# A change to a kernel

A Trainium2 kernel in raw Bass. Each change is traced through the code before it is run; then its result is given, and at the end why.

## The inputs

From the reference program:

~~~python
kernel_name = 'mk_xattn_ffn_d1_seqx_r8_0ee34e'
~~~

The reference program's inputs, by name, type and shape:

~~~text
x: float32 [16, 256, 128]
ctx_1024: float32 [16, 64, 128]
mask_1x1xSxS2_if1: int32 [1, 1, 256, 64]
L0_xattn_Wq: float32 [128, 128]
L0_xattn_Wk: float32 [128, 128]
L0_xattn_Wv: float32 [128, 128]
L0_xattn_Wo: float32 [128, 128]
L0_ffn_centroids: float32 [8, 128]
L0_ffn_routing_bias: float32 [8]
L0_ffn_Wfc_r: float32 [8, 512, 128]
L0_ffn_Wproj_r: float32 [8, 128, 512]
L0_ffn_Wfc_sh: float32 [2, 512, 128]
L0_ffn_Wproj_sh: float32 [2, 128, 512]
~~~

## The kernel

This version passes the check below. Parts that the changes do not touch are left out, as marked.

~~~python
import numpy as np
from contextlib import ExitStack
import concourse.bass as bass
from concourse import mybir
F32 = mybir.dt.float32
F16 = mybir.dt.float16
I32 = mybir.dt.int32
BF16 = mybir.dt.bfloat16
ALU = mybir.AluOpType
ACT = mybir.ActivationFunctionType
AX_X = mybir.AxisListType.X
AX_XY = mybir.AxisListType.XY
P = 128
D = 128
B, S, SK = 16, 256, 64
H, DK = 16, 8
HH = H // 2
PAIRS = B // 2
TILES = B * S // P
TP = TILES // PAIRS
UNITS = 2 * PAIRS
EXPERTS, SHARED = 8, 2
NE = EXPERTS + SHARED
F = 4 * D
FC = F // P
EPS = 1e-5
W_SCALE = 64.0
REGION = B * S + 2 * P
GT = 2 * P
MAX_TILES = (2 * B * S + EXPERTS * (GT - 1)) // GT
ROW = 2 * D + 2
NG = 8
ROUNDS, REST = divmod(MAX_TILES, NG)
QUAD = 4
GRP = 32
NGRP = P // GRP
LATE = PAIRS // 2
PORTIONS = ((0, TILES - 2 * TP), (TILES - 2 * TP, TILES))
WEIGHT_PARTS = ((0, 4), (4, 6), (6, NE), (0, 6), (6, NE))
LOW_UNITS = (3, 5, 6, 7)
WEIGHT_UNITS = ((), ((3, 0),), ((3, 1),), ((3, 2),), ((3, 3),), ((3, 4), (3, 5)), ((4, 0), (4, 1)), ((4, 2), (4, 3)))
LN2_STEPS = 5
QUARTER = 4
BASICS, BUILT = 6, 23
PAD_PARTS = 4 * QUARTER
SKIP = 1 << 20
NBANK = 8
BANK = 512
def xattn_moe_kernel(nc, x, ctx_t, wq_t, wk_t, wv_t, wo_t, cent_t, rbias, wfc_t, wproj_t, out, gathered, results):
    with ExitStack() as stack:
        def sb(name, shape, dt=F32):
            return stack.enter_context(nc.sbuf_tensor(name, shape, dt))
        def sem(name):
            return stack.enter_context(nc.semaphore(name))
        X = sb("X", [P, PAIRS, 2, 2, D])
# ... lines 56 to 65 left out
        V = sb("V", [P, PAIRS, D])
        kRep = sb("kRep", [P, PAIRS, HH, SK], F16)
        kPad = sb("kPad", [P, 2, 2, HH, 2, SK], F16)
        vPad = [sb(f"vPad{j}", [P, 2, HH * (GRP + DK)]) for j in range(2)]
        qRep = sb("qRep", [P, PAIRS, HH, S], F16)
        xn = sb("xn", [P, 2, TP, D])
# ... lines 72 to 86 left out
        Z = sb("Z", [P, 2, P])
        rZ = sb("rZ", [P, 2, P])
        E = sb("E", [P, 4, HH, P, 2])
# ... lines 90 to 97 left out
        before = sb("before", [P, P], BF16)
# ... lines 99 to 107 left out
        table = sb("table", [P, 2, -(-MAX_TILES // QUAD) * QUAD], I32)
        kPad_flat = kPad[:].rearrange("p j o g b s -> p (j o g b s)")
        padding = kPad_flat[:, 0:2 * ROW].rearrange("p (s r) -> p s r", s=2)
        x2_flat = x2[:].rearrange("p l t -> p (l t)")
# ... lines 112 to 120 left out
        NR = 12
        rt = E_flat[:, 0:NR * TILES * EXPERTS].rearrange("p (n t e) -> p n t e", n=NR, t=TILES)
        hid = sb("hid", [P, FC, BANK])
        q_rows = nc.dram_tensor("q_rows", (PAIRS, 2, P, 2 * S), F16, kind="Internal").ap()
# ... lines 125 to 129 left out
        wqP = xs_flat[:, 0:2 * D].bitcast(F32)
        wq, wk, wv = (xs_flat[:, 4 * D + 2 * D * i:6 * D + 2 * D * i].bitcast(F32)
                      for i in range(3))
        row_of = [q_flat[:, a * HH * S:(a + 1) * HH * S] for a in range(PAIRS)]
        ks = row_of[4].rearrange("p (l h n) -> p l h n", l=2, h=2)
        qs = row_of[7].rearrange("p (j l n) -> p j l n", j=2, l=2)
        gH, gL = (x.rearrange("p j c n -> p j (c n)")[:, :, 0:FC * GT].rearrange("p j (c n) -> p j c n", c=FC)
                  for x in (hidH, hidL))
        select = row_of[5][:, 0:2 * QUARTER * P].rearrange("p (l g m) -> p l g m", l=2, g=QUARTER)
        raw_w = [E_flat[:, 6144:8192].rearrange("p (e n) -> p e n", n=F),
                 row_of[6].bitcast(F32).rearrange("p (e n) -> p e n", n=F),
                 hid[:],
                 xs_flat[:, 10 * D:10 * D + 6 * 2 * F].bitcast(F32).rearrange("p (e n) -> p e n", n=F),
                 x2_flat[:, 0:4 * 2 * F].bitcast(F32).rearrange("p (e n) -> p e n", n=F)]
        high_w, low_w = ([w[:, lo:hi] for w, (lo, hi) in zip(ws, WEIGHT_PARTS)] for ws in (
            (wfcH, wfcH, wfcH, wprojH, wprojH), (wfcL, wfcL, wfcL, wprojL, wprojL)))
        iota8 = sb("iota8", [P, EXPERTS])
        banks = stack.enter_context(nc.psum_tensor("banks", [P, NBANK, BANK], F32))
        k_ps = [banks[:, i, :] for i in (0, 1)]
        v_ps = [banks[:, i, :] for i in (4, 5)]
        spread_ps = [[banks[:, 2 * i:2 * i + 2, :] for i in sides] for sides in ((1, 3), (0, 1))]
        t_ps = [banks[:, i, :] for i in (4, 5)]
        q_ps = [banks[:, i, :] for i in (6, 7)]
        t_in = [t_ps[0], t_ps[1], t_ps[0], t_ps[1]] + 4 * [banks[:, 6, :]]
        q_in = [q_ps[0], q_ps[1], q_ps[0], q_ps[1]] + 4 * [banks[:, 7, :]]
        scores = banks[:, 0:4, :]
        o_ps = banks[:, 4, :]
        y_ps = banks[:, 5, :]
        t2_ps = banks[:, 6:8, :]
        r_ps = banks[:, 6, :]
        rank_ps, tot_ps = (banks[:, 6, i * 256:i * 256 + 256].rearrange("p (e t) -> p e t", e=EXPERTS)
                           for i in (0, 1))
        up_ps = [banks[:, i, :] for i in (0, 1, 2, 3)]
        dn_ps = [banks[:, i, :] for i in (4, 5)]
        g_ps = [banks[:, i, 0:BANK // 2].bitcast(F16).rearrange("p (l q) -> p l q", l=2) for i in (6, 7)]
        ctx_loaded, wq_loaded, wo_loaded = sem("ctx_loaded"), sem("wq_loaded"), sem("wo_loaded")
        x_loaded = [sem(f"x_loaded{q}") for q in range(4)]
        weights_loaded, small_loaded = [sem(f"weights_loaded{i}") for i in range(5)], sem("small_loaded")
        masks = sem("masks")
        k_ready, v_ready = sem("k_ready"), sem("v_ready")
        khi_ready, klo_ready, V_ready = sem("khi_ready"), sem("klo_ready"), sem("V_ready")
        select_ready, wqP_ready, inv_step = sem("select_ready"), sem("wqP_ready"), sem("inv_step")
        spread, spread_out = ([sem(f"{n}{i}") for i in range(2)] for n in ("spread", "spread_out"))
        q_stored = [sem(f"q_stored{j}") for j in range(2)]
        q_loaded = [sem(f"q_loaded{a}") for a in range(PAIRS)]
        qhi_ready, qlo_ready = sem("qhi_ready"), sem("qlo_ready")
        high_ready, low_ready = ([sem(f"{n}_ready{i}") for i in range(5)] for n in ("high", "low"))
        weight_scaled, raw_scaled = sem("weight_scaled"), [sem(f"raw_scaled{i}") for i in (3, 4)]
        ln_step = sem("ln_step")
        mv_ready, sd_ready, rstd_ready = sem("mv_ready"), sem("sd_ready"), sem("rstd_ready")
        xn_ready, xn1_ready, t_ready, xnT_ready, q_ready = (
            sem(n) for n in ("xn_ready", "xn1_ready", "t_ready", "xnT_ready", "q_ready"))
        kPad_loaded, vPad_ready = [sem(f"kPad_loaded{j}") for j in range(2)], sem("vPad_ready")
        raw_ready, max_ready, s_ready = sem("raw_ready"), sem("max_ready"), sem("s_ready")
        exp_done, z_ready, rz_ready, attn_ready = (
            sem(n) for n in ("exp_done", "z_ready", "rz_ready", "attn_ready"))
        o_ready, oT_ready, y_ready, x_added = (sem(n) for n in ("o_ready", "oT_ready", "y_ready", "x_added"))
        xn2_ready, x2_added, t2_ready, hi_ready, lo_ready, x2_ready = (
            sem(n) for n in ("xn2_ready", "x2_added", "t2_ready", "hi_ready", "lo_ready", "x2_ready"))
        ln2_step, seed_ready, newton_step, rstd2_ready = (
            sem(n) for n in ("ln2_step", "seed_ready", "newton_step", "rstd2_ready"))
        route_ready, rstep, rneed, rexp = (sem(n) for n in ("route_ready", "rstep", "rneed", "rexp"))
        up_ready, h_ready, dn_ready, acc_done = (
            sem(n) for n in ("up_ready", "h_ready", "dn_ready", "acc_done"))
        late_ready, late_added = sem("late_ready"), sem("late_added")
        h32_ready, hlo_ready, gh32_ready, ghlo_ready = (
            sem(n) for n in ("h32_ready", "hlo_ready", "gh32_ready", "ghlo_ready"))
        member_ready, rank_ready, slot_ready, token2_ready, table_ready = (
            sem(n) for n in ("member_ready", "rank_ready", "slot_ready", "token2_ready", "table_ready"))
        scattered = [sem(f"scattered{i}") for i in range(2)]
        padding_ready, padded = sem("padding_ready"), sem("padded")
        xg_loaded = [sem(f"xg_loaded{i}") for i in range(NG)]
        gT_ready, xgT_ready, gup_ready, gh_ready, gdn_ready, yg_ready = (
            sem(n) for n in ("gT_ready", "xgT_ready", "gup_ready", "gh_ready", "gdn_ready", "yg_ready"))
        yg_stored = [sem(f"yg_stored{i}") for i in range(NG)]
        yk_loaded = [sem(f"yk_loaded{i}") for i in range(PAIRS)]
        own_waits = sem("own_waits")
        gate_ready, gated = sem("gate_ready"), sem("gated")
        combined, combined_half = sem("combined"), sem("combined_half")
        stored = sem("stored")
        block = stack.enter_context(nc.Block())
        @block.sync
        def _(sp):
            sp.dma_start(ctxT, ctx_t).then_inc(ctx_loaded, 16)
            sp.dma_start(wk, wk_t).then_inc(ctx_loaded, 16)
            sp.dma_start(wv, wv_t).then_inc(ctx_loaded, 16)
            xv = x.rearrange("(q t p c) d -> q p t (c d)", q=4, p=P, c=2)
            Xv = X[:].rearrange("p (q a) b c d -> p q (a b) (c d)", q=4)
            for q in range(4):
                sp.dma_start(Xv[:, q], xv[q]).then_inc(x_loaded[q], 16)
                if q == 0:
                    sp.dma_start(wq, wq_t).then_inc(wq_loaded, 16)
            def load_weights(i):
                lo, hi = WEIGHT_PARTS[i]
                sp.dma_start(raw_w[i], (wfc_t, wproj_t)[i // 3][:, lo:hi]).then_inc(weights_loaded[i], 16)
            for part in range(3):
                load_weights(part)
            ov = out.rearrange("(a b p c) d -> p a b (c d)", a=PAIRS, p=P, c=2)
            Xo = X[:].rearrange("p a b c d -> p a b (c d)")
            sp.wait_ge(masks, BASICS)
            for b in range(2):
                for half in range(2):
                    for j in range(NGRP):
                        sp.dma_start(wo[GRP * j + 2 * DK * b:GRP * j + 2 * DK * (b + 1), b, half, :],
                                     wo_t[64 * half + 2 * DK * j:64 * half + 2 * DK * (j + 1), :]).then_inc(wo_loaded, 16)
            def pad_k(pair, lo=0, hi=PAD_PARTS):
                j = pair % 2
                if pair > 1:
                    sp.wait_ge(raw_ready, 2 * pair - 2)
                for i in range(lo, hi):
                    r = slice(DK * i, DK * i + DK)
                    sp.dma_start(kPad[r, j, i % 2, :, i // 2 % 2], kRep[r, pair]).then_inc(kPad_loaded[j], 16)
            def store_q(n, j):
                sp.wait_ge(qlo_ready, 2 * n + j + 1)
                sp.dma_start(q_rows[2 * n + j].rearrange("l p n -> p l n"), qs[:, j]).then_inc(q_stored[j], 16)
            def load_q(n, j):
                pair = 2 * n + j
                sp.wait_ge(q_stored[j], 16 * n + 16)
                if pair == 6:
                    sp.wait_ge(low_ready[1], 2)
                if pair == 7:
                    sp.wait_ge(q_stored[0], 16 * n + 16)
                src = q_rows[pair].rearrange("l (r g) n -> (l r) (g n)", g=QUARTER)
                for i in range(2):
                    sp.dma_start(qRep[64 * i:64 * i + 64, pair].rearrange("p g q -> p (g q)"), src
                                 ).then_inc(q_loaded[pair], 16)
            sp.dma_start(cent[:], cent_t).then_inc(small_loaded, 16)
            sp.dma_start(bias8[:], rbias).then_inc(small_loaded, 16)
            sp.wait_ge(masks, BASICS + 2)
            for side in range(2):
                sp.wait_ge(spread_out[side], 2)
            pad_k(0, 0, 4)
            store_q(0, 0)
            pad_k(0, 4, 6)
            store_q(0, 1)
            pad_k(0, 6, 9)
            load_q(0, 0)
            pad_k(0, 9)
            load_q(0, 1)
            for part in range(3, 5):
                load_weights(part)
            pad_k(1)
            for j in range(2):
                store_q(1, j)
            for j in range(2):
                load_q(1, j)
            for n in range(2, PAIRS // 2):
                for j in range(2):
                    pad_k(2 * n + j - 2)
                    store_q(n, j)
                    load_q(n, j)
            for pair in range(PAIRS - 2, PAIRS):
                pad_k(pair)
            sp.wait_ge(padding_ready, 2)
            sp.wait_ge(table_ready, 1)
            for e in range(EXPERTS + 1):
                n = sp.value_load(counts[0:1, e:e + 1], min_val=0, max_val=B * S) if e < EXPERTS else 0
                rows = gathered[bass.ds(n + e * REGION, GT)]
                sp.dma_start(rows.rearrange("(s p) r -> p s r", p=P), padding).then_inc(padded, 16)
            sp.wait_ge(padded, 16 * (EXPERTS + 1))
            for portion, (lo, hi) in enumerate(PORTIONS):
                sp.wait_ge(scattered[portion], 16 * 2 * (hi - lo))
            def load_tile(j, k, n):
                if n is not None:
                    sp.wait_ge(yg_stored[k], 32 * n)
                    sp.sem_inc(own_waits, 1)
                row = sp.value_load(table[0:1, 1, bass.ds(j, 1)], min_val=0, max_val=EXPERTS * REGION)
                sp.dma_start(xg[:, k], gathered[bass.ds(row, GT)].rearrange("(s p) r -> p s r", p=P)
                             ).then_inc(xg_loaded[k], 16)
            for k in range(NG):
                load_tile(k, k, None)
            with sp.Fori(1, ROUNDS) as n:
                for k in range(NG):
                    load_tile(NG * n + k, k, n)
            for k in range(REST):
                load_tile(NG * ROUNDS + k, k, ROUNDS)
            for k in range(NG):
                sp.wait_ge(yg_stored[k], 32 * (ROUNDS + (k < REST)))
            rv = results.rearrange("(a p n) d -> a p (n d)", a=PAIRS, p=P)
            for a in range(PAIRS):
                sp.dma_start(yk[:, a].rearrange("p k t d -> p (k t d)"), rv[a]).then_inc(yk_loaded[a], 16)
            for a in range(PAIRS):
                sp.wait_ge(combined, a + 1)
                sp.dma_start(ov[:, a], Xo[:, a]).then_inc(stored, 16)
            sp.wait_ge(stored, 16 * PAIRS)
        @block.gpsimd
        def _(pool):
            g = nc.gpsimd
            built = [0]
            def then(ins):
                built[0] += 1
                ins.then_inc(masks, 1)
                pool.wait_ge(masks, built[0])
            then(g.memset(ident[:], 0.0))
            then(g.affine_select(out=ident[:], in_=ident[:], compare_op=ALU.not_equal, fill=1.0, base=0,
                                 pattern=[[-1, P]], channel_multiplier=1))
            then(g.memset(eps[:], EPS))
            then(g.memset(zero[:], 0.0))
            then(g.memset(wo[:], 0.0))
            then(g.memset(negI[:], 0.0))
            assert built[0] == BASICS, built
            then(g.affine_select(out=negI[:], in_=negI[:], compare_op=ALU.not_equal, fill=-1.0, base=0,
                                 pattern=[[-1, P]], channel_multiplier=1))
            then(g.memset(kPad_flat, 0.0))
            for i, value in enumerate((1.5, 1.0)):
                then(g.memset(consts[:, i], value))
            for j in range(2):
                then(g.memset(vPad[j][:], 0.0))
            then(g.memset(consts[:, 2], W_SCALE))
            then(g.iota(iota8[:], [[-1, EXPERTS]], base=EXPERTS, channel_multiplier=0,
                        allow_small_or_imprecise_dtypes=True))
            then(g.memset(ident16[:], 0.0))
            then(g.affine_select(out=ident16[:], in_=ident16[:], compare_op=ALU.not_equal, fill=1.0, base=0,
                                 pattern=[[-1, P]], channel_multiplier=1))
            then(g.memset(ones16[:], 1.0))
            then(g.affine_select(out=before[:], in_=ones16[:], compare_op=ALU.is_gt, fill=0.0, base=0,
                                 pattern=[[1, P]], channel_multiplier=-1))
            then(g.memset(newrow[:], 1.0))
            then(g.memset(newrow[:, :, 0:1], 0.0))
            then(g.iota(region[:], [[REGION, EXPERTS], [0, TILES]], base=0, channel_multiplier=0,
                        allow_small_or_imprecise_dtypes=True))
            then(g.iota(tile_no[:], [[1, MAX_TILES], [0, EXPERTS]], base=0, channel_multiplier=0,
                        allow_small_or_imprecise_dtypes=True))
            then(g.iota(token[:].rearrange("p k (a t) -> p k a t", t=TP), [[TP, 2], [2 * TP * P, PAIRS], [1, TP]], base=0,
                        channel_multiplier=2 * TP))
            assert built[0] == BUILT, built
            def scaled(part, e):
                w = raw_w[part][:, e]
                g.tensor_tensor(w, w, consts[:, 2, 0:1].broadcast_to([P, F]), ALU.mult).then_inc(weight_scaled, 1)
            def low_part(part, e):
                if part < 3:
                    pool.wait_ge(weight_scaled, WEIGHT_PARTS[part][0] + e + 1 - WEIGHT_PARTS[1][0])
                else:
                    pool.wait_ge(raw_scaled[part - 3], e + 1)
                pool.wait_ge(high_ready[part], e + 1)
                g.tensor_tensor(low_w[part][:, e], raw_w[part][:, e], high_w[part][:, e], ALU.subtract
                                ).then_inc(low_ready[part], 1)
            for part in (1, 2):
                pool.wait_ge(weights_loaded[part], 16)
                for e in range(raw_w[part].shape[1]):
                    scaled(part, e)
            for part in (1, 2):
                for e in range(raw_w[part].shape[1]):
                    low_part(part, e)
            def normalise(k, u):
                pool.wait_ge(rz_ready, u + 1)
                for half in range(2):
                    heads = E[:, k, half * HH // 2:half * HH // 2 + HH // 2]
                    g.tensor_tensor(heads, heads, rZ[:, k % 2, :].unsqueeze(1).unsqueeze(3).broadcast_to([P, HH // 2, P, 2]),
                                    ALU.mult).then_inc(attn_ready, 1)
            def inverse_deviation(n):
                pool.wait_ge(seed_ready, n + 1)
                y, z = rstd2[:], newton[:]
                ops = [(z, y, y, ALU.mult), (z, z, half_var[:], ALU.mult), (z, z, consts[:, 0], ALU.add),
                       (y, y, z, ALU.mult)] * 3
                ops += [(rstd2p1[:], y, consts[:, 1], ALU.add), (shift2[:], y, neg_mean[:], ALU.mult)]
                for i, (o, a, b, op) in enumerate(ops):
                    if i == len(ops) - 2 and n:
                        pool.wait_ge(x2_added, 2 * n)
                    ins = g.tensor_tensor(o, a, b, op)
                    if i < len(ops) - 1:
                        ins.then_inc(newton_step, 1)
                        pool.wait_ge(newton_step, n * (len(ops) - 1) + i + 1)
                    else:
                        ins.then_inc(rstd2_ready, 1)
            def ffn_inputs(pair, j):
                tiles = bass.ds(pair * TP, TP)
                pool.wait_ge(hi_ready, pair + 1)
                g.tensor_tensor(xs[:, tiles, D:2 * D], xn[:, j], xs[:, tiles, 0:D], ALU.subtract
                                ).then_inc(lo_ready, 1)
            def four_units(n):
                for k in range(4):
                    normalise(k, 4 * n + k)
                    if k == 0 and n > 1:
                        ffn_inputs(2 * n - 3, 1)
                    if n < 2:
                        for part, e in WEIGHT_UNITS[4 * n + k]:
                            low_part(part, e)
                    if k == 1 and n:
                        inverse_deviation(n - 1)
                if 0 < n < PAIRS // 2 - 1:
                    ffn_inputs(2 * n - 2, 0)
            for n in range(PAIRS // 2):
                four_units(n)
            def add_norm(pair, j):
                xv = X[:, pair].rearrange("p b c d -> p (b c) d")
                g.tensor_tensor(xv, xv, xn[:, j], ALU.add).then_inc(late_added, 1)
            for j in range(2):
                pool.wait_ge(hi_ready, LATE + j + 1)
                add_norm(LATE + j, j)
            pool.wait_ge(raw_ready, UNITS)
            g.memset(padding, 0.0).then_inc(padding_ready, 1)
            pool.wait_ge(padding_ready, 1)
            g.iota(padding[:, :, 2 * D:ROW].bitcast(I32), [[0, 2], [0, 1]], base=SKIP, channel_multiplier=0
                   ).then_inc(padding_ready, 1)
            for portion, (lo, hi) in enumerate(PORTIONS):
                for k in range(2):
                    if k == 0:
                        pool.wait_ge(slot_ready, portion + 1)
                    else:
                        if portion:
                            for j in range(2):
                                pool.wait_ge(late_ready, 3 + j)
                                add_norm(PAIRS - 2 + j, j)
                        pool.wait_ge(token2_ready, portion + 1)
                    for i in range(lo, hi):
                        g.indirect_dma_start(
                            out=gathered, out_offset=bass.IndirectOffsetOnAxis(ap=slot[:, k, i:i + 1], axis=0),
                            in_=xs[:, i, :], in_offset=None, bounds_check=EXPERTS * REGION - 1,
                            oob_is_err=False).then_inc(scattered[portion], 16)
            def results_out(i, k):
                pool.wait_ge(yg_ready, i + 1)
                pool.sem_inc(own_waits, 1)
                for h in range(2):
                    g.indirect_dma_start(
                        out=results,
                        out_offset=bass.IndirectOffsetOnAxis(ap=xg[:, k, h, 2 * D:ROW].bitcast(I32), axis=0),
                        in_=yg[:, k, h, :], in_offset=None, bounds_check=2 * B * S - 1,
                        oob_is_err=False).then_inc(yg_stored[k], 16)
            with pool.Fori(0, ROUNDS) as n:
                for k in range(NG):
                    results_out(NG * n + k, k)
            for k in range(REST):
                results_out(NG * ROUNDS + k, k)
        @block.scalar
        def _(act):
            s = nc.scalar
            act.wait_ge(masks, BASICS)
            s.activation(tables[:, 0:1], eps[:], ACT.Sqrt, bias=eps[:])
            for half in range(2):
                act.wait_ge(k_ready, half + 1)
                s.activation(ks[:, 0, half], k_ps[half], ACT.Copy).then_inc(khi_ready, 1)
            def deviation(q):
                tiles = slice(2 * TP * q, 2 * TP * q + 2 * TP)
                act.wait_ge(mv_ready, q + 1)
                s.activation(sd[:, tiles], mv[:, tiles, 1], ACT.Sqrt, bias=eps[:]).then_inc(sd_ready, 1)
            def highs(part, lo, hi):
                if part == 0:
                    act.wait_ge(weights_loaded[0], 16)
                for e in range(lo, hi):
                    if part:
                        act.wait_ge(weight_scaled, WEIGHT_PARTS[part][0] + e + 1 - WEIGHT_PARTS[1][0])
                    s.activation(high_w[part][:, e], raw_w[part][:, e], ACT.Copy, scale=1.0 if part else W_SCALE
                                 ).then_inc(high_ready[part], 1)
            def high_and_scaled(part, e):
                if e == 0:
                    act.wait_ge(weights_loaded[part], 16)
                w = raw_w[part][:, e]
                s.activation(high_w[part][:, e], w, ACT.Copy, scale=W_SCALE).then_inc(high_ready[part], 1)
                s.activation(w, w, ACT.Copy, scale=W_SCALE).then_inc(raw_scaled[part - 3], 1)
            def spread_k_out(half):
                act.wait_ge(spread[0], half + 1)
                s.activation(kRep[:, :, half * QUARTER:half * QUARTER + 2].rearrange("p a g s -> p g a s"),
                             spread_ps[half][0].rearrange("p g (a s) -> p g a s", s=SK), ACT.Copy).then_inc(spread_out[0], 1)
            def first_norm(pair):
                act.wait_ge(rstd_ready, pair // 2 + 1)
                if pair > 1:
                    act.wait_ge(t_ready, pair - 1)
                j = pair % 2
                for i in range(TP):
                    at = slice(pair * TP + i, pair * TP + i + 1)
                    last = s.activation(xn[:, j, i], X[:, pair, i // 2, i % 2, :], ACT.Identity,
                                        bias=shift[:, at], scale=rstd[:, at])
                last.then_inc((xn_ready, xn1_ready)[j], 1)
            def copy_xnT(pair):
                act.wait_ge(t_ready, pair + 1)
                s.activation(xnT[:, pair % 2], t_in[pair], ACT.Copy).then_inc(xnT_ready, 1)
            def high_q(pair):
                act.wait_ge(q_ready, pair + 1)
                if pair > 1:
                    act.wait_ge(q_stored[pair % 2], 16 * (pair // 2))
                s.activation(qs[:, pair % 2, 0], q_in[pair], ACT.Copy).then_inc(qhi_ready, 1)
            def spread_v(j, pair):
                for b in range(2):
                    r = slice(64 * b, 64 * b + 64)
                    dst = vPad[j][r].rearrange("p a (h s) -> p a h s", s=GRP + DK)[:, :, :, 2 * DK * b:2 * DK * b + DK]
                    src = V[r, pair, :].rearrange("p (a h d) -> p a h d", a=2, d=DK)
                    last = s.activation(dst, src, ACT.Copy)
                last.then_inc(vPad_ready, 1)
            spread_k_out(0)
            deviation(0)
            first_norm(1)
            spread_k_out(1)
            for pair in range(2):
                copy_xnT(pair)
            for pair in range(2):
                high_q(pair)
            highs(0, 0, 4)
            deviation(1)
            for pair in range(2, 4):
                first_norm(pair)
            deviation(2)
            for pair in range(2, 4):
                copy_xnT(pair)
            deviation(3)
            highs(1, 0, 2)
            for pair in range(2, 4):
                high_q(pair)
            s.activation(tables[:, 1:2], eps[:], ACT.Exp)
            act.wait_ge(masks, BUILT)
            def prologue_rest(u):
                if u == 0:
                    for i in range(2):
                        act.wait_ge(v_ready, i + 1)
                        s.activation(V[:, 4 * i:4 * i + 4], v_ps[i], ACT.Copy).then_inc(V_ready, 1)
                    act.wait_ge(V_ready, 2)
                    spread_v(0, 0)
                    first_norm(4)
                    highs(2, 0, 2)
                if u == 1:
                    copy_xnT(4)
                    spread_v(1, 1)
                    highs(2, 2, 4)
                if u == 2:
                    high_q(4)
                    first_norm(5)
                if u == 3:
                    copy_xnT(5)
                    first_norm(6)
                if u == 4:
                    high_q(5)
                    copy_xnT(6)
                    first_norm(7)
                if u == 5:
                    high_q(6)
                    copy_xnT(7)
                if u == 6:
                    high_q(7)
                for part, e in WEIGHT_UNITS[u]:
                    high_and_scaled(part, e)
            def copy_o(u, k):
                act.wait_ge(o_ready, u + 1)
                s.activation(oT[:, k % 2], o_ps[:, 0:2 * P], ACT.Copy).then_inc(oT_ready, 1)
            def exps(u, k, again):
                if again:
                    act.wait_ge(o_ready, u - 3)
                for i in range(2):
                    act.wait_ge(s_ready, 2 * u + i + 1)
                    s.activation(E[:, k, 4 * i:4 * i + 4].rearrange("p g q o -> p g o q"),
                                 scores[:, 2 * i:2 * i + 2].rearrange("p b (g o q) -> p (b g) o q", o=2, q=P), ACT.Exp,
                                 scale=DK ** -0.5).then_inc(exp_done, 1)
            def second_norm(n, j, again):
                pair = 2 * n + j
                act.wait_ge(rstd2_ready, n + 1)
                if again:
                    act.wait_ge(lo_ready, pair - 1)
                for i in range(TP):
                    at = slice(j * TP + i, j * TP + i + 1)
                    last = s.activation(xn[:, j, i], X[:, pair, i // 2, i % 2, :], ACT.Identity,
                                        bias=shift2[:, at], scale=rstd2[:, at])
                last.then_inc(xn2_ready, 1)
                act.wait_ge(xn2_ready, pair + 1)
                s.activation(xs[:, bass.ds(pair * TP, TP), 0:D], xn[:, j], ACT.Copy).then_inc(hi_ready, 1)
            def add_norm(n, j):
                pair = 2 * n + j
                act.wait_ge(xn2_ready, pair + 1)
                for i in range(TP):
                    xv = X[:, pair, i // 2, i % 2, :]
                    at = slice(j * TP + i, j * TP + i + 1)
                    last = s.activation(xv, xv, ACT.Identity, bias=shift2[:, at], scale=rstd2p1[:, at])
                last.then_inc(x2_added, 1)
            def copy_x2(pair):
                act.wait_ge(t2_ready, pair + 1)
                s.activation(x2[:, :, bass.ds(pair * BANK, BANK)], t2_ps, ACT.Copy).then_inc(x2_ready, 1)
            def four_units(n, first=False, second=False, third=False, last=False):
                for k in range(4):
                    u = 4 * n + k
                    if first and k == 3:
                        act.wait_ge(low_ready[0], 4)
                    exps(u, k, not first)
                    if not (first and k < 2):
                        if not first:
                            act.wait_ge(y_ready, u - 3)
                        copy_o(u - 2, k)
                    if first or second:
                        prologue_rest(u)
                    if k == 0 and not (first or second):
                        second_norm(n - 2, 1, not third)
                    if k == 1 and not first:
                        spread_v(1, 2 * n + 1)
                    if k in (1, 2) and not (first or second):
                        add_norm(n - 2, k - 1)
                        if third and k == 1:
                            act.wait_ge(low_ready[4], 4)
                        copy_x2(2 * n - 5 + k)
                    if k == 3 and not last:
                        spread_v(0, 2 * n + 2)
                if second:
                    act.wait_ge(low_ready[3], 6)
                if not first:
                    second_norm(n - 1, 0, not second)
            four_units(0, first=True)
            four_units(1, second=True)
            four_units(2, third=True)
            four_units(3, last=True)
            second_norm(PAIRS // 2 - 2, 1, True)
            def gelus(i, e, again, x2_pair=None):
                if again:
                    act.wait_ge(dn_ready, i - 1)
                for c in range(FC):
                    if c == FC - 1 and x2_pair:
                        copy_x2(x2_pair)
                    act.wait_ge(up_ready, i * FC + c + 1)
                    if again or e:
                        act.wait_ge(hlo_ready, i * FC + c - 3)
                    s.activation(hid[:, c], up_ps[c], ACT.Gelu, scale=1.0 / W_SCALE).then_inc(h32_ready, 1)
                    s.activation(hidH[:, e, c], up_ps[c], ACT.Gelu, scale=1.0 / W_SCALE).then_inc(h_ready, 1)
            def sigmoid_exps(portion):
                lo, hi = PORTIONS[portion]
                act.wait_ge(rneed, 2 * portion + 2)
                s.activation(rt[:, 1:3, lo:hi], rt[:, 1:3, lo:hi], ACT.Exp, scale=-1.0).then_inc(rexp, 1)
            act.wait_ge(y_ready, UNITS - 3)
            copy_o(UNITS - 2, 0)
            for pair in (LATE, LATE + 1):
                copy_x2(pair)
            sigmoid_exps(0)
            act.wait_ge(y_ready, UNITS - 2)
            copy_o(UNITS - 1, 1)
            for i in range(2):
                gelus(i, i, False)
            for i in range(2):
                gelus(2 + i, i, True, x2_pair=PAIRS - 2 + i)
            gelus(4, 0, True)
# ... lines 653 to 661 left out
            def routed_gelus(i, j, again):
                if again:
                    act.wait_ge(gdn_ready, i - 1)
                for c in range(2):
                    act.wait_ge(gup_ready, 2 * i + c + 1)
                    if again:
                        act.wait_ge(ghlo_ready, 2 * i + c - 3)
                    s.activation(hid[:, 2 * j + c], up_ps[2 * j + c], ACT.Gelu, scale=1.0 / W_SCALE
                                 ).then_inc(gh32_ready, 1)
                    s.activation(gH[:, j, 2 * c:2 * c + 2], up_ps[2 * j + c].rearrange("p (c q) -> p c q", c=2),
                                 ACT.Gelu, scale=1.0 / W_SCALE).then_inc(gh_ready, 1)
# ... lines 673 to 690 left out
        def _(dve):
            v = nc.vector
            v.memset(select, 0.0).then_inc(select_ready, 1)
            dve.wait_ge(select_ready, 1)
            dve.wait_ge(masks, BASICS)
            groups = ident[:].rearrange("p (b g x) -> p g b x", b=2, g=QUARTER)
            for low in range(2):
# ... lines 698 to 701 left out
            def first_stats(q):
                dve.wait_ge(x_loaded[q], 16)
                own = range(8 * q, 8 * q + 8)
                for i in own:
                    last = v.bn_stats(stats1[:, i, :], X[:, i // 4, i // 2 % 2, i % 2, :])
                last.then_inc(ln_step, 1)
                dve.wait_ge(ln_step, q + 1)
                for i in own:
                    last = v.bn_aggr(mv[:, i, :], stats1[:, i, :])
                last.then_inc(mv_ready, 1)
            def inverse(i):
                tiles = slice(2 * TP * i, 2 * TP * i + 2 * TP)
                dve.wait_ge(sd_ready, i + 1)
                v.reciprocal(rstd[:, tiles], sd[:, tiles]).then_inc(inv_step, 1)
                dve.wait_ge(inv_step, i + 1)
                v.scalar_tensor_tensor(shift[:, tiles], mv[:, tiles, 0], -1.0, rstd[:, tiles], ALU.mult, ALU.mult
                                       ).then_inc(rstd_ready, 1)
            def first_norm():
                for i in range(TP):
                    last = v.tensor_scalar(xn[:, 0, i], X[:, 0, i // 2, i % 2, :], mv[:, i:i + 1, 0],
                                           rstd[:, i:i + 1], ALU.subtract, ALU.mult)
                last.then_inc(xn_ready, 1)
            def lows(part, lo, hi):
                for e in range(lo, hi):
                    dve.wait_ge(high_ready[part], e + 1)
                    v.scalar_tensor_tensor(low_w[part][:, e], raw_w[part][:, e], W_SCALE, high_w[part][:, e],
                                           ALU.mult, ALU.subtract).then_inc(low_ready[part], 1)
            def low_q(pair):
                dve.wait_ge(qhi_ready, pair + 1)
                v.tensor_tensor(qs[:, pair % 2, 1], q_in[pair], qs[:, pair % 2, 0], ALU.subtract).then_inc(qlo_ready, 1)
            def low_k(half):
                dve.wait_ge(khi_ready, half + 1)
                v.tensor_tensor(ks[:, 1, half], k_ps[half], ks[:, 0, half], ALU.subtract).then_inc(klo_ready, 1)
            def spread_k_out(half):
                dve.wait_ge(spread[1], half + 1)
                v.tensor_copy(kRep[:, :, half * QUARTER + 2:half * QUARTER + 4].rearrange("p a g s -> p g a s"),
                              spread_ps[half][1].rearrange("p g (a s) -> p g a s", s=SK)).then_inc(spread_out[1], 1)
            low_k(0)
            first_stats(0)
# ... lines 741 to 758 left out
            def pair_stats(n, j):
                step = LN2_STEPS * n + 2 * j
                own = range(j * TP, j * TP + TP)
                dve.wait_ge(x_added, 4 * n + 2 * j + 2)
                for i in own:
                    last = v.bn_stats(stats[:, i, :], X[:, 2 * n + j, i // 2 % 2, i % 2, :])
                last.then_inc(ln2_step, 1)
                dve.wait_ge(ln2_step, step + 1)
                dve.sem_inc(own_waits, 1)
                for i in own:
                    last = v.bn_aggr(mv2[:, i, :], stats[:, i, :])
                last.then_inc(ln2_step, 1)
            def deviation_seed(n, again):
                if again:
                    dve.wait_ge(xn2_ready, 2 * n)
                    dve.sem_inc(own_waits, 1)
                dve.wait_ge(ln2_step, LN2_STEPS * n + 4)
                v.tensor_scalar(var2[:], mv2[:, :, 1], EPS, None, ALU.add).then_inc(ln2_step, 1)
                dve.wait_ge(ln2_step, LN2_STEPS * n + 5)
                v.tensor_scalar(half_var[:], var2[:], -0.5, None, ALU.mult)
                v.tensor_scalar(neg_mean[:], mv2[:, :, 0], -1.0, None, ALU.mult)
                v.tensor_scalar(rstd2[:].bitcast(I32), var2[:].bitcast(I32), -0.5, float(0x5f3759df),
                                ALU.mult, ALU.add).then_inc(seed_ready, 1)
            def max_heads(u, k):
                dve.wait_ge(raw_ready, u + 1)
                v.tensor_reduce(Mx[:, k % 2, :], scores.rearrange("p b (h q) -> p q (b h)", q=P),
                                AX_X, ALU.max).then_inc(max_ready, 1)
            def sum_heads(u, k):
                dve.wait_ge(exp_done, 2 * u + 2)
                v.tensor_reduce(Z[:, k % 2, :], E[:, k].rearrange("p g q o -> p q g o"), AX_XY,
                                ALU.add).then_inc(z_ready, 1)
                dve.wait_ge(z_ready, u + 1)
                v.reciprocal(rZ[:, k % 2, :], Z[:, k % 2, :]).then_inc(rz_ready, 1)
            def add_attention(u, qh, pair):
                dve.wait_ge(y_ready, u + 1)
                v.tensor_tensor(X[:, pair, :, qh, :], X[:, pair, :, qh, :],
                                y_ps[:, 0:2 * D].rearrange("p (b d) -> p b d", b=2), ALU.add).then_inc(x_added, 1)
            def split_centroids():
                dve.wait_ge(small_loaded, 32)
                v.tensor_copy(centH[:], cent[:]).then_inc(rstep, 1)
                dve.wait_ge(rstep, 1)
                v.tensor_tensor(centL[:], cent[:], centH[:], ALU.subtract).then_inc(rstep, 1)
# ... lines 801 to 826 left out
            def late_low(pair, j):
                tiles = slice(pair * TP, pair * TP + TP)
                v.tensor_tensor(xs[:, tiles, D:2 * D], xn[:, j], xs[:, tiles, 0:D], ALU.subtract
                                ).then_inc(late_ready, 1)
# ... lines 831 to 835 left out
            def add_shared(pair, j):
                if pair < LATE:
                    dve.wait_ge(x2_added, pair + 1)
                else:
                    dve.wait_ge(late_added, pair - LATE + 1)
                dve.wait_ge(dn_ready, SHARED * pair + SHARED)
                xv = X[:, pair].rearrange("p b c d -> p (b c d)")
                v.scalar_tensor_tensor(xv, dn_ps[j], 1.0 / W_SCALE, xv, ALU.mult, ALU.add).then_inc(acc_done, 1)
            def low_hidden(i, c):
                dve.wait_ge(h_ready, i * FC + c + 1)
                dve.wait_ge(h32_ready, i * FC + c + 1)
                if i > 1:
                    dve.wait_ge(dn_ready, i - 1)
                v.tensor_tensor(hidL[:, i % 2, c], hid[:, c], hidH[:, i % 2, c], ALU.subtract
                                ).then_inc(hlo_ready, 1)
            steps = [2]
            def then(ins):
                steps[0] += 1
                ins.then_inc(rstep, 1)
                dve.wait_ge(rstep, steps[0])
            cum, tot = (rt[:, i].rearrange("p t e -> p (t e)").rearrange("p (e t) -> p e t", e=EXPERTS)
                        for i in (10, 11))
            def scores_in(portion):
                lo, hi = PORTIONS[portion]
                t, tok8 = slice(lo, hi), [P, hi - lo, EXPERTS]
                dve.wait_ge(route_ready, portion + 1)
                raw = r_ps[:, 0:(hi - lo) * EXPERTS].rearrange("p (t e) -> p t e", e=EXPERTS)
                then(v.tensor_copy(rt[:, 0, t], raw))
                v.tensor_copy(rt[:, 1, t], rt[:, 0, t]).then_inc(rneed, 1)
                v.tensor_tensor(rt[:, 2, t], rt[:, 0, t], bias8[:].unsqueeze(1).broadcast_to(tok8), ALU.add
                                ).then_inc(rneed, 1)
            def choose(portion, i=None):
                def low(c):
                    if i is not None:
                        low_hidden(i, c)
                lo, hi = PORTIONS[portion]
                t, tok8 = slice(lo, hi), [P, hi - lo, EXPERTS]
                def all8(x):
                    return x.unsqueeze(2).broadcast_to(tok8)
                def pick(scores_, slot, k):
                    then(v.tensor_reduce(r1[:, k, t], scores_, AX_X, ALU.max))
                    then(v.tensor_tensor(rt[:, slot, t], scores_, all8(r1[:, k, t]), ALU.is_equal))
                    then(v.tensor_tensor(rt[:, slot, t], rt[:, slot, t], iota8[:].unsqueeze(1).broadcast_to(tok8),
                                         ALU.mult))
                    then(v.tensor_reduce(r1[:, k + 1, t], rt[:, slot, t], AX_X, ALU.max))
                    then(v.tensor_tensor(rt[:, slot + 1, t], rt[:, slot, t], all8(r1[:, k + 1, t]), ALU.is_equal))
# ... lines 882 to 893 left out
            def place(portion, i):
                lo, hi = PORTIONS[portion]
                t = slice(lo, hi)
                dve.wait_ge(rank_ready, portion + 1)
                then(v.tensor_copy(tot[:, :, t], tot_ps[:, :, 0:hi - lo]))
# ... lines 899 to 915 left out
            def low_expert(i):
                for c in range(FC):
                    low_hidden(i, c)
                    if c == 1 and i % 2 == 0:
                        add_shared(i // 2 - 1, (i // 2 - 1) % 2)
            def second_rows(portion):
                lo, hi = PORTIONS[portion]
                dve.wait_ge(scattered[portion], 16 * (hi - lo))
                v.tensor_copy(xs[:, lo:hi, 2 * D:ROW].bitcast(I32), token[:, 1, lo:hi].unsqueeze(2)
                              ).then_inc(token2_ready, 1)
# ... lines 926 to 1017 left out
            def routed_copies(i, k, again):
                dve.wait_ge(gT_ready, i + 1)
                if again:
                    dve.wait_ge(gup_ready, 2 * i - 2)
                v.tensor_copy(xgT[:, k % 2], g_ps[k % 2]).then_inc(xgT_ready, 1)
            def results_out(i, k):
                dve.wait_ge(gdn_ready, i + 1)
                v.tensor_scalar(yg[:, k].rearrange("p s d -> p (s d)"), dn_ps[k % 2][:, 0:2 * D], 1.0 / W_SCALE, None,
                                ALU.mult).then_inc(yg_ready, 1)
            def routed_lows(i, j):
                for c in range(2):
                    dve.wait_ge(gh_ready, 2 * i + c + 1)
                    dve.wait_ge(gh32_ready, 2 * i + c + 1)
                    v.tensor_tensor(gL[:, j, 2 * c:2 * c + 2], hid[:, 2 * j + c].rearrange("p (c q) -> p c q", c=2),
                                    gH[:, j, 2 * c:2 * c + 2], ALU.subtract).then_inc(ghlo_ready, 1)
# ... lines 1033 to 1064 left out
        def _(pe):
# ... lines 1066 to 1072 left out
            def spread_k(half):
                pe.wait_ge(klo_ready, half + 1)
                for side in range(2):
                    if half and side:
                        pe.wait_ge(spread_out[0], 1)
                    for g in range(2):
                        o = spread_ps[half][side][:, g, :]
                        t.matmul(o, select[:, 0, 2 * side + g], ks[:, 0, half], start=True, stop=False)
                        last = t.matmul(o, select[:, 1, 2 * side + g], ks[:, 1, half], start=False, stop=True)
                    last.then_inc(spread[side], 1)
            pe.wait_ge(select_ready, 2)
            for half in range(2):
                spread_k(half)
            def project_v():
                pe.wait_ge(xnT_ready, 4)
                for i in range(2):
                    for p in range(4):
                        last = t.matmul(v_ps[i][:, D * p:D * p + D], ctxT[:, 4 * i + p].rearrange("p b s -> p (b s)"), wv,
                                        start=True, stop=True)
                    last.then_inc(v_ready, 1)
            pe.wait_ge(masks, BASICS)
            pe.wait_ge(wqP_ready, 1)
            def transposes(pair):
                pe.wait_ge((xn_ready, xn1_ready)[pair % 2], pair // 2 + 1)
                if pair in (2, 3):
                    pe.wait_ge(xnT_ready, pair - 1)
                if pair == 4:
                    pe.wait_ge(qlo_ready, 3)
                if pair > 4:
                    pe.wait_ge(xnT_ready, pair)
                for i in range(TP):
                    last = t.transpose(t_in[pair][:, P * i:P * i + P], xn[:, pair % 2, i, :], ident[:])
                last.then_inc(t_ready, 1)
# ... lines 1106 to 1117 left out
            for pair in range(2):
                transposes(pair)
            pe.wait_ge(spread_out[1], 1)
            for pair in range(2):
                project_q(pair)
            for pair in range(2, 4):
                transposes(pair)
            for pair in range(2, 4):
                project_q(pair)
            pe.wait_ge(masks, BUILT)
            def prologue_rest(u):
                if u in (2, 4, 5, 6):
                    project_q(4 + (2, 4, 5, 6).index(u))
                if u in (1, 3, 4, 5):
                    transposes(4 + (1, 3, 4, 5).index(u))
            def raw_scores(u, k, pair, first):
                for i in range(4):
                    if not first and i % 2 == 0:
                        pe.wait_ge(exp_done, 2 * u + i // 2 - 1)
                    for h in range(4 * i, 4 * i + 4):
                        at = 2 * (h // 2 % QUARTER) + h // HH
                        last = t.matmul(scores[:, i, P * (h % 4):P * (h % 4) + P],
                                        kPad[:, k // 2, h % 2, h // 2].rearrange("p b s -> p (b s)"),
                                        qRep[:, pair, at, P * (k % 2):P * (k % 2) + P],
                                        start=(h % 4 == 0), stop=False, skip_group_check=True)
                last.then_inc(raw_ready, 1)
            def minus_max(u, k):
                pe.wait_ge(max_ready, u + 1)
                for i in range(4):
                    last = t.matmul(scores[:, i, :], negI[:], Mx[:, k % 2, :].unsqueeze(1).broadcast_to([P, 4, P]),
                                    start=False, stop=True, skip_group_check=True)
                    if i % 2:
                        last.then_inc(s_ready, 1)
            def weighted_values(u, k, half):
                pe.wait_ge(attn_ready, 2 * u + half + 1)
                for odd in range(2):
                    for j in range(NGRP):
                        at = 2 * j * (GRP + DK) + odd * GRP
                        last = t.matmul(o_ps[GRP * j:GRP * j + GRP, P * half:P * half + P],
                                        vPad[k // 2][:, half, at:at + GRP], E[:, k, half * HH // 2 + j, :, odd],
                                        start=(odd == 0), stop=(odd == 1))
                if half:
                    last.then_inc(o_ready, 1)
            def project_out(u, k, first):
                pe.wait_ge(oT_ready, u + 1)
                if not first:
                    pe.wait_ge(x_added, u)
                for b in range(2):
                    for half in range(2):
                        last = t.matmul(y_ps[:, D * b:D * b + D], oT[:, k % 2, half], wo[:, b, half],
                                        start=(half == 0), stop=(half == 1))
                last.then_inc(y_ready, 1)
            for side in range(2):
                pe.wait_ge(spread_out[side], 2)
            def four_units(n, first=False, inputs=False):
                for k in range(4):
                    u = 4 * n + k
                    if k % 2 == 0:
                        pe.wait_ge(kPad_loaded[k // 2], 16 * PAD_PARTS * (n + 1))
                        pe.wait_ge(q_loaded[2 * n + k // 2], 32)
                    raw_scores(u, k, 2 * n + k // 2, first and k == 0)
# ... lines 1179 to 1223 left out
            def route(portion):
                lo, hi = PORTIONS[portion]
                pe.wait_ge(x2_ready, hi // TP)
                for i in range(lo, hi):
                    tok = slice(P * i, P * i + P)
                    o = r_ps[:, EXPERTS * (i - lo):EXPERTS * (i - lo) + EXPERTS]
                    t.matmul(o, x2[:, 0, tok], centL[:], start=True, stop=False)
                    t.matmul(o, x2[:, 1, tok], centH[:], start=False, stop=False)
                    last = t.matmul(o, x2[:, 0, tok], centH[:], start=False, stop=True)
                last.then_inc(route_ready, 1)
            def ranks(portion):
                lo, hi = PORTIONS[portion]
                pe.wait_ge(member_ready, portion + 1)
                t.matmul(rank_ps[:, :, 0:hi - lo], before[:], member[:, :, lo:hi], start=True, stop=True)
                t.matmul(tot_ps[:, :, 0:hi - lo], ones16[:], member[:, :, lo:hi], start=True, stop=True
                         ).then_inc(rank_ready, 1)
            def shared_up(pair, e, i, c, first=False):
                if not first:
                    pe.wait_ge(h_ready, i * FC + c - 3)
                f = slice(c * P, c * P + P)
                tok = bass.ds(pair * BANK, BANK)
                t.matmul(up_ps[c], wfcH[:, e, f], x2[:, 1, tok], start=True, stop=False)
                t.matmul(up_ps[c], wfcL[:, e, f], x2[:, 0, tok], start=False, stop=False)
                t.matmul(up_ps[c], wfcH[:, e, f], x2[:, 0, tok], start=False, stop=True).then_inc(up_ready, 1)
            def shared_expert(pair, j, e, i, dn_reused=True, first=False, last=False):
                for c in range(FC):
# ... lines 1250 to 1256 left out
                    for q in range(TP):
                        o, tok, f = dn_ps[j][:, P * q:P * q + P], slice(P * q, P * q + P), slice(c * D, c * D + D)
                        t.matmul(o, hidH[:, e, c, tok], wprojL[:, e, f], start=(e == 0 and c == 0 and q == 0),
                                 stop=False, skip_group_check=True)
# ... lines 1261 to 1298 left out
            def gather_transpose(i, k, n, first_two=False):
                pe.wait_ge(xg_loaded[k], 16 * n + 16)
                if not first_two:
                    pe.wait_ge(xgT_ready, i - 1)
                for l in range(2):
                    for h in range(2):
                        last = t.transpose(g_ps[k % 2][:, l, P * h:P * h + P], xg[:, k, h, D * l:D * l + D],
                                           ident16[:])
                last.then_inc(gT_ready, 1)
            def experts_of(i, count):
                _, values = nc.values_load_multi_w_load_instructions(
                    table[0:1, 0, bass.ds(i, count)], engines=[mybir.EngineType.PE], min_val=0, max_val=EXPERTS - 1,
                    skip_runtime_bounds_check_because="the table's entries are clamped to 0..EXPERTS - 1 on VectorE")
                return [value + SHARED for value in values]
# ... lines 1313 to 1325 left out
            def routed_down(i, k, e, first):
# ... lines 1327 to 1330 left out
                for h in range(2):
                    for c in range(FC):
                        o, tok, f = dn_ps[j][:, P * h:P * h + P], slice(P * h, P * h + P), bass.ds(c * D, D)
                        t.matmul(o, gH[:, j, c, tok], wprojL[:, e, f], start=(c == 0), stop=False)
                        t.matmul(o, gH[:, j, c, tok], wprojH[:, e, f], start=False, stop=False)
# ... lines 1336 to 1373 left out
def kernel(**inputs):
# ... lines 1375 to 1392 left out
    aps = [nc.dram_tensor(k, a.shape, mybir.dt.from_np(a.dtype), kind="ExternalInput").ap()
           for k, a in arrays.items()]
    out = nc.dram_tensor("out", (B * S, D), F32, kind="ExternalOutput").ap()
    gathered = nc.dram_tensor("gathered", (EXPERTS * REGION + GT, ROW), F16, kind="Internal").ap()
    results = nc.dram_tensor("results", (2 * B * S, D), F32, kind="Internal").ap()
# ... lines 1398 to 1401 left out
~~~

## The check

Each version is built for the chip and then run in the instruction-level simulator with its race detector on. The run must end, and the outputs must be finite and agree with the reference within bounds. A version can fail by a data race, a semaphore race, a deadlock, NaN or inf, wrong values, a read of memory that it has not written, or a refusal by the build. The simulator fills memory that was never written with NaN and refuses most reads of bytes that still belong to an earlier tile.

## Change 1, to the kernel above

~~~diff
--- before.py
+++ after.py
@@ -262,9 +262,9 @@
             store_q(0, 0)
             pad_k(0, 4, 6)
             store_q(0, 1)
-            pad_k(0, 6, 9)
+            pad_k(0, 6, 8)
             load_q(0, 0)
-            pad_k(0, 9)
+            pad_k(0, 8, 10)
             load_q(0, 1)
             for part in range(3, 5):
                 load_weights(part)
@@ -514,6 +514,12 @@
                 copy_xnT(pair)
             for pair in range(2):
                 high_q(pair)
+            for side in range(2):
+                act.wait_ge(spread_out[side], 2)
+            act.wait_ge(masks, BASICS + 2)
+            for i in range(10, PAD_PARTS):
+                r = slice(DK * i, DK * i + DK)
+                act.dma_start(kPad[r, 0, i % 2, :, i // 2 % 2], kRep[r, 0]).then_inc(kPad_loaded[0], 16)
             highs(0, 0, 4)
             deviation(1)
             for pair in range(2, 4):
~~~

### Trace

1. Hunks.
 - SP: `pad_k(0, 6, 9)` becomes `pad_k(0, 6, 8)`, and `pad_k(0, 9)` becomes `pad_k(0, 8, 10)`. This touches kPad side 0, kRep pair 0 and `kPad_loaded[0]`.
 - ACT: after `high_q(1)` there are waits on `spread_out[0]`, `spread_out[1]` and `masks`, then six DMAs, i = 10..15, into kPad side 0, each adding 16 to `kPad_loaded[0]`.

2. Coverage. `PAD_PARTS = 4 * QUARTER` is 16. SP issues i = 0..3, 4..5, 6..7 and 8..9, ten DMAs; ACT issues 10..15, six. Each i appears once. The first ACT trip, i = 10, uses rows 80..87, parity 0, b = 1; a middle trip, i = 13, uses rows 104..111, parity 1, b = 0; the last, i = 15, uses rows 120..127, parity 1, b = 1. These are the same slices that `pad_k` forms with pair = 0 and j = 0. No rows overlap between the queues.

3. Legality. `kPad[r, 0, i % 2, :, i // 2 % 2]` is [8, 8, 64] F16 and `kRep[r, 0]` is [8, 8, 64] F16. There is no cast and no transpose. Partitions sit in dim 0 on both sides. The Trainium skill's DMA page counts a plain DMA from ACT as HWDGE, like one from SP, and its semaphore reaches a full 16. Each row gives few descriptors, far below 65,535.

4. Are the sources written before the ACT reads? `kRep` has two writers. ACT's `spread_k_out(0)` and `spread_k_out(1)` write groups 0..1 and 4..5 and bring `spread_out[0]` to 2. DVE's copies write groups 2..3 and 6..7 and bring `spread_out[1]` to 2. The new loop waits both at 2, including ACT's own, so issue order is not relied on.

5. Is the zero fill ordered before the DMA writes? Pool's `then` count is 6 at BASICS, 7 at the second negI instruction and 8 at `g.memset(kPad_flat, 0.0)`. `act.wait_ge(masks, BASICS + 2)` waits for 8, the value SP uses. Pool waits on each increment in turn, so 8 means the memset has completed.

6. Can the shared count be met early? PE waits `kPad_loaded[0]` at 16 * 16 * 1 = 256 for n = 0. The supply is SP 160 plus ACT 96, exactly 256. The skill warns that two DMAs in flight may jointly satisfy a partial threshold. Here the threshold is the whole sum of all sixteen, so a missing engine completion on either queue keeps it below 256.

7. Can round 1 add to that count first? SP's `pad_k(2)` waits `raw_ready` at 2 * 2 - 2 = 2. PE increments `raw_ready` for units 0 and 1 only after its wait of 256. Thus the next 256 increments, and the overwrites of side 0, follow all six ACT writes and the PE reads. For n = 1 the threshold is 512, for n = 3 it is 1024; SP supplies sixteen DMAs each time. The later `padding` memset waits `raw_ready` at UNITS.

8. Does the new ACT wait close a cycle? `spread_out[0]` is 2 from ACT's earlier work. `spread_out[1]` at 2 needs DVE after `spread[1]` reaches 2. PE's `spread_k(1)` needs `klo_ready` 2 and `spread_out[0]` 1, and PE runs it before the transposes; ACT has already passed `q_ready` 2, so PE has finished it. What remains is DVE's place for `spread_k_out(1)`, in left-out lines 741 to 758. A cycle would need DVE to wait, ahead of it, on something that ACT now gives later, such as `high_ready[0]` or `sd_ready` 2. The printed lines show no such order. SP's first store is also behind `spread_out` 2.

9. Does SP's shorter list break its own order? `store_q`, `load_q` and `load_weights` keep their order. `load_q(0, 1)` merely comes earlier, still behind `q_stored[1]` at 16. ACT's later `high_q(2)` needs `q_stored[0]` 16, from SP's `store_q(0, 0)`, which waits `qlo_ready` 1; ACT's `high_q(0)`, already done, allows that. PE's first scores wait for 256 as before, and ACT's DMAs need nothing from those scores.

10. Weighing. Data, zero fill and reuse are ordered by printed waits. The riskiest access is ACT's write of kPad rows 80..127 on a semaphore shared with SP; PE's wait for the exact total of 256 closes it. The residual doubt is DVE's hidden order around `spread_k_out(1)`. The forecast is a pass.

Verdict before the run: it passes the check (chance of passing: 80 in 100).

### Result

The version passed the check. It also gave the right result on a Trainium2 chip.

## Why change 1 passed

A near version failed with a data race:

~~~text
RaceCondition: Single-core race (core 0)
WRITE(kPad) without proper synchronization with prior op WRITE(kPad) which is Pool instruction #13, but this WRITE is only synchronized with Pool instructions through #11. The current op is SDMA packets on HWDGE queue of Activation (qActDynamicHW) engines 0,1,2,3,4,5,6,7 (#0 on engine 0).
Prior Instruction I-853 :  PL Memset wait:S[masks]>=7 out=[dt.float16@kPad_set:[[4096, 128], [1, 4096]]] mode=Const constant=0  update:S[masks]++1
[cut]
~~~

From that version to this one:

~~~diff
--- before.py
+++ after.py
@@ -517,4 +517,5 @@
             for side in range(2):
                 act.wait_ge(spread_out[side], 2)
+            act.wait_ge(masks, BASICS + 2)
             for i in range(10, PAD_PARTS):
                 r = slice(DK * i, DK * i + DK)
~~~

The likeliest break is the order between Pool's `then(g.memset(kPad_flat, 0.0))` and the six new `act.dma_start` writes into `kPad`. The memset clears all 128 partitions; the DMAs write rows 80 to 127. ACT's earlier wait, `act.wait_ge(masks, BASICS)`, asks for 6, while the memset makes the eighth `masks` increment: six basics, the second negI instruction, then `kPad_flat`. The `spread_out` waits order only the `kRep` writes and say nothing of the memset.

`act.wait_ge(masks, BASICS + 2)` asks for 8, so the zero fill has completed first. The near version lacks just this line. Its message names the pair: a `WRITE(kPad)` on the Activation queue against the Pool memset, #13, which itself waits `S[masks]>=7`, with the DMA synchronised with Pool only through #11. That fits the earlier wait for 6.

In the original kernel SP issued these DMAs after its own `sp.wait_ge(masks, BASICS + 2)`; moving them to ACT left that wait behind. The deciding rule, that a write needs synchronization covering another engine's earlier write to the same bytes, comes from the message; the counts come from the code.

On the other side, PE waits for 256 on `kPad_loaded[0]`, the total of SP's 160 and ACT's 96.

The trace in hindsight. The forecast was right. Step 5 decided it: it counted the memset as the eighth `masks` increment and matched it to the new wait, the very line whose absence made the near version race. Steps 6 and 7 close the shared semaphore: 160 + 96 = 256, and the next round waits for two `raw_ready` increments. Step 8 rested partly on left-out lines for DVE's place of `spread_k_out(1)`; the simulator pass shows no deadlock there, and the separate right result on a chip shows that it ran to the end there too.

To carry over. When DMAs move to another engine's queue, list every wait that stood before them on the old engine, including the one for an initial memset of the destination, and count what the new engine has already waited for on the same semaphore.
